# A change to a kernel

A Trainium2 kernel in Tile. Each change is traced through the code before it is run; then its result is given, and at the end why.

## The inputs

From the reference program:

~~~python
kernel_name = 'mk_gnn_ffn_d4_gnn_r16_bab3b4'
~~~

The reference program's inputs, by name, type and shape:

~~~text
x: float32 [625, 512]
src: int32 [20000]
dst: int32 [20000]
edge_attr_4: float32 [20000, 4]
edge_attr_8: float32 [20000, 8]
L0_gnn_W1: float32 [512, 512]
L0_gnn_b1: float32 [512]
L0_gnn_W2: float32 [512, 512]
L0_gnn_b2: float32 [512]
L0_ffn_Ws: float32 [512, 8]
L0_ffn_bs: float32 [8]
L0_ffn_W1: float32 [8, 512, 128]
L0_ffn_b1: float32 [8, 128]
L0_ffn_W2: float32 [8, 128, 512]
L0_ffn_b2: float32 [8, 512]
L1_gnn_W_up0: float32 [128, 128]
L1_gnn_W_up1: float32 [128, 128]
L1_gnn_W_mlp1: float32 [8, 64]
L1_gnn_W_mlp2: float32 [64, 64]
L1_gnn_W_mlp3: float32 [64, 64]
L1_gnn_W_mlp4: float32 [64, 512]
L1_gnn_W_out0: float32 [256, 128]
L1_gnn_W_out1: float32 [256, 128]
L1_ffn_W1: float32 [128, 512]
L1_ffn_b1: float32 [128]
L1_ffn_W2: float32 [128, 128]
L1_ffn_b2: float32 [128]
L1_ffn_W3: float32 [512, 128]
L1_ffn_b3: float32 [512]
L2_gnn_W: float32 [512, 1024]
L2_gnn_b: float32 [512]
L2_ffn_W_ih: float32 [4, 2048, 512]
L2_ffn_W_hh: float32 [4, 2048, 512]
L2_ffn_b_ih: float32 [4, 2048]
L2_ffn_b_hh: float32 [4, 2048]
L2_ffn_W_sel: float32 [4, 1536]
L2_ffn_b_sel: float32 [4]
L3_gnn_W_l: float32 [512, 512]
L3_gnn_b_l: float32 [512]
L3_gnn_W_r: float32 [512, 512]
L3_gnn_gamma: float32 [512]
L3_gnn_beta: float32 [512]
L3_ffn_w_q: float32 [512, 512]
L3_ffn_keys: float32 [8, 256, 2, 32]
L3_ffn_weight_down_embed: float32 [4096, 512]
L3_ffn_weight_up_embed: float32 [4096, 512]
~~~

## The kernel

This version passes the check below. Parts that the changes do not touch are left out, as marked.

~~~python
import math
from contextlib import ExitStack
import concourse.bass as bass
import concourse.tile as tile
from concourse import mybir
from concourse.bass import ds
from concourse.masks import make_identity
from concourse._compat import with_exitstack
F32 = mybir.dt.float32
BF16 = mybir.dt.bfloat16
F16 = mybir.dt.float16
I32 = mybir.dt.int32
U32 = mybir.dt.uint32
AF = mybir.ActivationFunctionType
ALU = mybir.AluOpType
AX = mybir.AxisListType
PSUM = bass.MemoryType.PSUM
DRAM = bass.MemoryType.DRAM
PE = mybir.EngineType.PE
DVE = mybir.EngineType.DVE
N = 625
D = 512
P = 125
NT = N // P
# ... lines 25 to 27 left out
EG = 4
NG = EJ // EG
# ... lines 30 to 32 left out
IGFO = [0, 2, 1, 3]
@with_exitstack
def kernel_body(ctx: ExitStack, tc: tile.TileContext, a: dict, out: bass.AP):
    nc = tc.nc
    keep = ctx.enter_context(tc.tile_pool(name="keep", bufs=1))
    dram = ctx.enter_context(tc.tile_pool(name="dram", bufs=1, space=DRAM))
    def rows_of(ap, n):
        return bass.AP(tensor=ap.tensor, offset=ap.offset, ap=[[0, P], [1, n]])
    x = keep.tile([P, NT, D], F32, name="x")
    nc.sync.dma_start(x, a["x"].rearrange("(t p) d -> p t d", p=P))
    ident = keep.tile([128, 128], F32, name="ident")
    make_identity(nc, ident)
    ones = keep.tile([128, 128], F32, name="ones")
# ... lines 46 to 52 stand in the diff
    icnt = keep.tile([P, NT], F32, name="icnt")
    def layernorm(pool, n, xs, nt):
        rows = xs.shape[0]
# ... lines 56 to 85 left out
    with tc.tile_pool(name="w0", bufs=1) as w0:
# ... lines 87 to 106 left out
        with tc.tile_pool(name="ab1", bufs=1) as ab1, tc.tile_pool(name="ab", bufs=4) as ab:
# ... lines 108 to 113 left out
            nc.gpsimd.iota(nodes, pattern=[[1, N]], base=0, channel_multiplier=0,
                           allow_small_or_imprecise_dtypes=True)
# ... lines 116 to 121 left out
                        hd = ab.tile([P, w], F16, name="hd")
# ... lines 123 to 131 left out
            pc = psum.tile([P, NT], F32, name="cnt")
# ... lines 133 to 149 left out
                    ps = psum.tile([P, D], F32, name="mm")
# ... lines 151 to 162 left out
                ps = psum.tile([P, P], F32, name="mm")
# ... lines 164 to 175 left out
                ps = psum.tile([P, 8], F32, name="cnt")
# ... lines 177 to 179 left out
                mx = l0w.tile([P, 1], F32, name="mx")
# ... lines 181 to 202 left out
                    ps = psum.tile([P, D], F32, name="mm")
# ... lines 204 to 209 left out
    with tc.tile_pool(name="l1", bufs=1) as l1:
# ... lines 211 to 231 left out
        nc.gpsimd.iota(nodes, pattern=[[1, N]], base=0, channel_multiplier=0,
                       allow_small_or_imprecise_dtypes=True)
# ... lines 234 to 248 left out
                ps = psum.tile([P, 4, 128], F32, name="mm")
# ... lines 250 to 272 left out
            fl = l1u.tile([1, 3, NT], F32, name="fl")
# ... lines 274 to 305 left out
        with tc.tile_pool(name="ed", bufs=1) as ed, \
# ... lines 307 to 321 left out
            with tc.tile_critical(), ExitStack() as sems:
                te, ac, ve, gp = nc.tensor, nc.scalar, nc.vector, nc.gpsimd
                h3w = h3T.rearrange("p g e -> p (g e)")
                def semaphore(name):
                    return sems.enter_context(nc.semaphore(f"l1_{name}"))
                def take(engine, sem, n):
                    engine.wait_ge(sem, n).then_inc(sem, -n)
# ... lines 329 to 340 left out
                    gp.inc_swdge_sem([g2d[v]], [16], mode="add")
# ... lines 342 to 438 left out
                def sums(i, v, n):
                    for k in range(2):
# ... lines 441 to 443 left out
                        mm.wait_op(d2p if k else a2p, n, "sem-ge").then_inc(p2d_s if k else p2a, 1)
                te.sem_inc(p2d_s, 2)
                te.sem_inc(p2a, 2)
                for i in range(NT):
# ... lines 448 to 477 left out
                    mm.then_inc(p2e, 1)
# ... lines 479 to 490 left out
                ps = psum.tile([P, 4, 128], F32, name="mm")
# ... lines 492 to 498 left out
    with tc.tile_pool(name="w2", bufs=1) as w2:
        whh = w2.tile([128, 4 * 8192], F32, name="whh")
        steps = N - 1
        dt = 1.0 / steps
        with tc.tile_pool(name="rk", bufs=1) as rk, tc.tile_pool(name="rkw", bufs=3) as rkw:
# ... lines 504 to 548 left out
            df, big = (rk.tile([128, steps], F32, name=n) for n in ("df", "big"))
            cnt = rk.tile([128, 1], F32, name="moved")
            flag = rk.tile([1, 1], I32, name="flag")
            with tc.tile_pool(name="rkps", bufs=1, space=PSUM) as psum:
                p2, p1 = ([psum.tile([128, 512], F32, name=f"{n}{i}") for i in range(3)]
                          for n in ("p2", "p1"))
                pf = psum.tile([1, 1], F32, name="pf")
                with tc.tile_critical(), ExitStack() as sems:
                    te, ac, ve = nc.tensor, nc.scalar, nc.vector
                    three = [PE, mybir.EngineType.Activation, DVE]
                    class Channel:
                        def __init__(self, name, reader):
                            self.sem = sems.enter_context(nc.semaphore(name))
                            self.reader, self.n = reader, 0
                        def mark(self, ins):
                            ins.then_inc(self.sem, 1)
                            self.n += 1
                            return self, self.n
                    def after(ins, token):
                        return ins.wait_op(token[0].sem, token[1], "sem-ge") if token else ins
                    def wait(engine, token):
                        return engine.wait_ge(token[0].sem, token[1])
# ... lines 571 to 579 left out
                    with nc.body("rk_sweep", valid_engines=three):
                        ready = [None] * 3
                        for old, new in ((vs[0], vs[1]), (vs[1], vs[0])):
# ... lines 583 to 589 left out
                            for s in range(4):
# ... lines 591 to 620 left out
                                elif s == 3:
# ... lines 622 to 629 left out
                                    for ch in chunks:
# ... lines 631 to 634 left out
                                        ready[ch] = d2a.mark(wait(ve, t))
                                if check and s == 0:
                                    dd = d2d.mark(after(ve.tensor_tensor(
                                        df, df, df, ALU.mult), dd))
                                elif check and s == 1:
                                    dd = d2p.mark(after(ve.scalar_tensor_tensor(
                                        big, big, 2.0 ** -40, df, ALU.max, ALU.is_lt,
                                        accum_out=cnt), dd))
# ... lines 643 to 646 left out
                        d2p.mark(wait(ve, dd))
                        ready = d2a.mark(wait(ve, dd))
                        for c in channels:
                            c.reader.wait_ge(c.sem, c.n).then_inc(c.sem, -c.n)
# ... lines 651 to 654 left out
            with tc.tile_pool(name="rkps2", bufs=2, space=PSUM) as psum:
# ... lines 656 to 663 left out
                nc.gpsimd.iota(tdt, pattern=[[1, N]], base=0, channel_multiplier=0,
                               allow_small_or_imprecise_dtypes=True)
                nc.vector.tensor_scalar(tdt, tdt, dt, None, ALU.mult)
                for t in range(NT):
                    ps = psum.tile([P, D], F32, name="mm")
# ... lines 669 to 671 left out
        with tc.tile_pool(name="l2", bufs=1) as l2, tc.tile_pool(name="l2w", bufs=2) as l2w, \
                tc.tile_pool(name="l2ps", bufs=2, space=PSUM) as psum:
            wT = l2.tile([128, 2 * NC, D], F32, name="wT")
            nc.sync.dma_start(wT, a["L2_gnn_WT"].rearrange("(c p) d -> p c d", p=128))
            br = l2.tile([1, D], F32, name="br")
            nc.sync.dma_start(br, a["L2_gnn_b"].unsqueeze(0))
            for s in range(4):
                nc.sync.dma_start(whh[:, s * 8192:(s + 1) * 8192], a["L2_ffn_W_hhT"][s])
            n = l2.tile([P, NT, D], F32, name="n")
            nT = l2.tile([128, NC, N], F32, name="nT")
            gT = l2.tile([128, NC, N], F32, name="gT")
# ... lines 683 to 697 stand in the diff
                    tc.tile_pool(name="gxps0", bufs=2, space=PSUM) as psum:
                n = gxn.tile([P, NT, D], F32, name="n")
                layernorm(gxn, n, x, NT)
                transposed(psum, nT, n)
            with tc.tile_pool(name="gxw", bufs=2) as gxw, \
                    tc.tile_pool(name="gxps", bufs=3, space=PSUM) as psum:
# ... lines 704 to 710 left out
                    ps = psum.tile([P, 4], F32, name="sel")
                    product(ps, [(nT[:, c, tok(t)], wsx[:, c, :]) for c in range(NC)])
                    nc.vector.tensor_tensor(lx[:, t, 0:4], ps, bsel, ALU.add)
                nc.sync.dma_start(xl.rearrange("(t p) s -> p t s", p=P), lx)
# ... lines 715 to 718 left out
                nc.vector.tensor_tensor(bi, bi, bh, ALU.add)
                for cb in range(16):
                    wih = gxw.tile([128, NC, 512], F32, name="wih")
# ... lines 722 to 728 stand in the diff
                            ps = psum.tile([128, w], F32, name="mm")
# ... lines 730 to 915 stand in the diff
        wr = l3.tile([128, NC, D], F32, name="wr")
        nc.sync.dma_start(wr, a["L3_gnn_W_rT"].rearrange("(c p) d -> p c d", p=128))
        bgb = l3.tile([128, 3, NC], F32, name="bgb")
        for i, name in enumerate(("b_l", "gamma", "beta")):
# ... lines 920 to 925 left out
        nc.sync.dma_start(wdT, a["L3_ffn_downT"].rearrange("(c p) k -> p c k", p=128))
        wu = l3.tile([128, 2, D], F32, name="wu")
# ... lines 928 to 935 stand in the diff
                    nc.tensor.transpose(ps[:, b, :], hall[:, tok(t), b], ident)
                xv = x[:, t, :].rearrange("p (j b q) -> p b j q", j=4, b=4)
# ... lines 938 to 943 stand in the diff
            layernorm(l3w, n, x, NT)
            transposed(psum, nT, n)
            aggregated(psum, gT, n)
            hT = l3g.tile([128, NC, N], F32, name="hT")
            st = l3g.tile([128, NC, 2, 6], F32, name="st")
            mv = l3g.tile([128, NC, 2], F32, name="mv")
# ... lines 950 to 971 left out
                ps = psum.tile([P, NC, 128], F32, name="mm")
# ... lines 973 to 976 left out
        with tc.tile_pool(name="pr", bufs=1) as pr, tc.tile_pool(name="prw", bufs=2) as prw, \
                tc.tile_pool(name="prps", bufs=2, space=PSUM) as psum:
# ... lines 979 to 990 left out
            for t in range(NT):
# ... lines 992 to 997 left out
                for h in range(8):
                    r0, hc = (h % 4) * 32, h // 4
# ... lines 1000 to 1061 left out
    whh = g["L2_ffn_W_hh"].reshape(4, 4, 4, 128, 4, 4, 32)[:, IGFO]
# ... lines 1063 to 1067 left out
    sel = g["L2_ffn_W_sel"]
    hc = np.zeros((128, 8, 8), sel.dtype)
# ... lines 1070 to 1092 left out
~~~

## The check

Each version is built for the chip and then run in the instruction-level simulator with its race detector on. The run must end, and the outputs must be finite and agree with the reference within bounds. A version can fail by a data race, a semaphore race, a deadlock, NaN or inf, wrong values, a read of memory that it has not written, or a refusal by the build. The simulator fills memory that was never written with NaN and refuses most reads of bytes that still belong to an earlier tile. Tile gives a tile its slot at its first write; tiles of one tag take their slots in the order in which the code first writes them, while other ready work may be reordered; a deadlock over slots is found when the kernel is built.

## Change 1, to the kernel above

~~~diff
--- before.py
+++ after.py
@@ -46,7 +46,10 @@
     nc.vector.memset(ones, 1.0)
     eps = keep.tile([128, 1], F32, name="eps")
     nc.vector.memset(eps, LN_EPS)
-    adj = keep.tile([P, NT, N], F32, name="adj")
+    adjm = keep.tile([128, NT * N], F32, name="adj")
+    adj = adjm[:P].rearrange("p (t n) -> p t n", t=NT)
+    adj_d = dram.tile([P, NT * N], F32, name="adj_d")
+    hall = adjm[:, 0:4 * N].rearrange("p (t b) -> p t b", b=4)
     src_i = keep.tile([P, EJ], I32, name="src_i")
     nc.sync.dma_start(src_i, a["srcT"])
     dst_f = keep.tile([P, EJ], F32, name="dst_f")
@@ -683,15 +686,15 @@
             layernorm(l2w, n, x, NT)
             transposed(psum, nT, n)
             aggregated(psum, gT, n)
+            nc.sync.dma_start(adj_d, adjm[:P])
             for t in range(NT):
                 ps = psum.tile([P, D], F32, name="mm")
                 product(ps, [(nT[:, c, tok(t)], wT[:, c, :]) for c in range(NC)]
                         + [(gT[:, c, tok(t)], wT[:, NC + c, :]) for c in range(NC)]
                         + [(ones[:1, :P], br)])
                 nc.vector.tensor_tensor(x[:, t, :], x[:, t, :], ps, ALU.add)
-        gx = dram.tile([128, 64, N], F32, name="gx")
+        gx = dram.tile([128, 16, N, 4], F32, name="gx")
         xl = dram.tile([N, 8], F32, name="xl")
-        hd = dram.tile([128, N, 4], F32, name="hd")
         with tc.tile_pool(name="gxk", bufs=1) as gxk:
             nT = gxk.tile([128, NC, N], F32, name="nT")
             with tc.tile_pool(name="gxn", bufs=1) as gxn, \
@@ -722,7 +725,7 @@
                     nc.sync.dma_start(
                         wih, a["L2_ffn_W_ihT"][:, cb * 512:(cb + 1) * 512].rearrange(
                             "(c p) q -> p c q", p=128))
-                    go = gxw.tile([128, 4, N], F32, name="go")
+                    go = gxw.tile([128, N, 4], F32, name="go")
                     for b in range(4):
                         col = bi[:, cb * 4 + b:cb * 4 + b + 1]
                         for o, w in HALVES:
@@ -730,186 +733,410 @@
                             product(ps, [(wih[:, c, b * 128:(b + 1) * 128], nT[:, c, o:o + w])
                                          for c in range(NC)])
                             if o == 0:
-                                nc.vector.tensor_scalar(go[:, b, o:o + w], ps, col, None, ALU.add)
+                                nc.vector.tensor_scalar(go[:, o:o + w, b], ps, col, None, ALU.add)
                             else:
-                                nc.scalar.activation(go[:, b, o:o + w], ps, AF.Identity, bias=col)
-                    nc.scalar.dma_start(gx[:, cb * 4:(cb + 1) * 4, :], go)
+                                nc.scalar.activation(go[:, o:o + w, b], ps, AF.Identity, bias=col)
+                    nc.scalar.dma_start(gx[:, cb], go)
+        M, LC, CH = 8, (N - 1) // 8, 6
         with tc.tile_pool(name="ls", bufs=1) as ls, \
                 tc.tile_pool(name="lsps", bufs=1, space=PSUM) as psum:
-            lu = 24
-            xb = ls.tile([128, 8 * (N - 1)], F32, name="xb")
-            nc.sync.dma_start(xb, bass.AP(tensor=xl.tensor, offset=xl.offset + 8,
-                                          ap=[[0, 128], [1, 8 * (N - 1)]]))
+            xr = ls.tile([128, 8 * LC], F32, name="xr")
+            nc.vector.memset(xr, 0.0)
+            nc.sync.dma_start(xr[0:M], bass.AP(tensor=xl.tensor, offset=xl.offset + 8,
+                                          ap=[[8 * LC, M], [1, 8 * LC]]))
             wsel = ls.tile([128, 8, 8], F32, name="wsel")
             nc.sync.dma_start(wsel, a["L2_ffn_W_selhc"])
-            ring = ls.tile([128, 64, 2 * lu], F32, name="ring")
-            hring = ls.tile([128, 2 * lu, 4], F32, name="hring")
-            cc = ls.tile([128, 9], F32, name="cc")
-            ff = ls.tile([128, 8], F32, name="ff")
+            ring = ls.tile([128, 2, 16, M, CH, 4], F32, name="ring")
+            seen = ls.tile([128, LC // CH, 2, 4 * M], F32, name="seen")
+            cc = ls.tile([128, 8 * M + 1], F32, name="cc")
+            cs = cc[:, 1:8 * M + 1].rearrange("p (k m two) -> p k m two", k=4, two=2)[:, :, :, 0]
+            ff = ls.tile([128, 8 * M], F32, name="ff")
             nc.vector.memset(ff, 0.0)
-            hc = ls.tile([128, 4], F32, name="hc")
+            hh = ls.tile([128, 4, 2 * M], F32, name="hh")
+            hm = ls.tile([128, 4, 4, 2 * M], F32, name="hm")
+            nc.vector.memset(hh, 0.0)
+            nc.vector.memset(hm, 0.0)
+            h = hh[:, :, 0:M]
             col = {n: ls.tile([128, w], F32, name=n) for n, w in
-                   (("tig", 256), ("tf", 128), ("to", 128), ("gig", 8), ("gf", 4), ("go", 4),
-                    ("si", 4), ("tg", 4), ("tc", 4), ("so", 4))}
-            mx = ls.tile([1, 8], F32, name="mx")
-            ix = ls.tile([1, 8], U32, name="ix")
-            pl = psum.tile([1, 512], F32, name="pl")
+                   (("tig", 256), ("tf", 128), ("to", 128), ("gig", 8 * M), ("gf", 4 * M),
+                    ("go", 4 * M), ("si", 4 * M), ("tg", 4 * M), ("tc", 4 * M), ("so", 4 * M))}
+            mbx = ls.tile([128, 4, 4, M], F32, name="mbx")
+            hot_m = ls.tile([128, M], F32, name="hot_m")
+            gm = ls.tile([128, 16, 4, M], F32, name="gm")
+            g2 = ls.tile([128, 2, 16 * M], F32, name="g2")
+            gs = ls.tile([128, 16 * M], F32, name="gs")
+            mx = ls.tile([M, 8], F32, name="mx")
+            ix = ls.tile([M, 8], U32, name="ix")
+            ix_f = ls.tile([M, 1], F32, name="ix_f")
+            md = ls.tile([M, 4, M], F32, name="md")
+            cnt = ls.tile([1, 8], F32, name="cnt")
+            nc.vector.memset(cnt, -1.0)
+            hx, hi = ls.tile([1, 8], F32, name="hx"), ls.tile([1, 8], U32, name="hi")
+            hi_f = ls.tile([1, 1], F32, name="hi_f")
+            fl = ls.tile([1, 8], I32, name="fl")
+            state = ls.tile([128, 2, 4, M], F32, name="state")
+            df = ls.tile([128, 2, 4 * M], F32, name="df")
+            big = ls.tile([128, 2, 4 * M], F32, name="big")
+            nc.vector.memset(big, 0.0)
+            moved = ls.tile([128, 1], F32, name="moved")
+            nc.vector.memset(moved, 1.0)
+            flag = ls.tile([1, 1], I32, name="flag")
+            cell = ls.tile([M, 4, M], F32, name="cell")
+            nc.gpsimd.iota(cell, pattern=[[1, 4], [0, M]], base=0, channel_multiplier=0,
+                           allow_small_or_imprecise_dtypes=True)
+            cell0 = ls.tile([1, 4], F32, name="cell0")
+            nc.gpsimd.iota(cell0, pattern=[[1, 4]], base=0, channel_multiplier=0,
+                           allow_small_or_imprecise_dtypes=True)
+            cell1 = ls.tile([1, 4], F32, name="cell1")
+            nc.gpsimd.iota(cell1, pattern=[[1, 4]], base=1, channel_multiplier=0,
+                           allow_small_or_imprecise_dtypes=True)
+            cold = ls.tile([1, 4], F32, name="cold")
+            nc.vector.tensor_scalar(cold, cell0, 0.0, None, ALU.is_gt)
+            nc.vector.tensor_tensor(cold, cold, cell1, ALU.mult)
+            pl = psum.tile([M, 8], F32, name="pl")
+            mb = psum.tile([128, 4, M], F32, name="mb")
+            pcnt = psum.tile([1, 1], F32, name="pcnt")
             pig = psum.tile([128, 512], F32, name="pig")
             pf = psum.tile([128, 512], F32, name="pf")
             po = psum.tile([128, 512], F32, name="po")
             for t in (pig, pf, po):
                 nc.vector.memset(t, 0.0)
-            g0 = ls.tile([128, 16], F32, name="g0")
-            nc.sync.dma_start(g0, gx[:, 0:16, 0])
-            nc.scalar.activation(col["si"], g0[:, 0:4], AF.Sigmoid)
-            nc.scalar.activation(col["tg"], g0[:, 4:8], AF.Tanh)
-            nc.vector.tensor_tensor(cc[:, 1:9:2], col["si"], col["tg"], ALU.mult)
-            nc.scalar.activation(col["tc"], cc[:, 1:9:2], AF.Tanh)
-            nc.scalar.activation(col["so"], g0[:, 12:16], AF.Sigmoid)
-            nc.vector.tensor_tensor(hc, col["so"], col["tc"], ALU.mult)
-            h0 = ls.tile([128, 4], F32, name="h0")
-            nc.vector.tensor_copy(h0, hc)
-            nc.sync.dma_start(hd[:, 0, :], h0)
+            g0 = ls.tile([128, 4, 4], F32, name="g0")
+            nc.sync.dma_start(g0, gx[:, 0:4, 0, :])
+            c0, h0 = ls.tile([128, 4], F32, name="c0"), ls.tile([128, 4], F32, name="h0")
+            s3 = [ls.tile([128, 4], F32, name=f"s3{i}") for i in range(3)]
+            nc.scalar.activation(s3[0], g0[:, 0, :], AF.Sigmoid)
+            nc.scalar.activation(s3[1], g0[:, 1, :], AF.Tanh)
+            nc.vector.tensor_tensor(c0, s3[0], s3[1], ALU.mult)
+            nc.scalar.activation(s3[1], c0, AF.Tanh)
+            nc.scalar.activation(s3[2], g0[:, 3, :], AF.Sigmoid)
+            nc.vector.tensor_tensor(h0, s3[1], s3[2], ALU.mult)
+            nc.vector.tensor_copy(hall[:, 0, :], h0)
+            nc.vector.tensor_copy(cs, c0.unsqueeze(2).to_broadcast([128, 4, M]))
+            nc.vector.tensor_copy(h, h0.unsqueeze(2).to_broadcast([128, 4, M]))
             with tc.tile_critical(), ExitStack() as sems:
                 def semaphore(name):
-                    return sems.enter_context(nc.semaphore(name))
-                p2d, d2a, a2d, d2d = (semaphore(n) for n in ("p2d", "d2a", "a2d", "d2d"))
-                d2p_h, d2p_s, a2p = (semaphore(n) for n in ("d2p_h", "d2p_s", "a2p"))
-                filled, freed = ([semaphore(f"{n}{i}") for i in range(2)]
-                                 for n in ("filled", "freed"))
+                    return sems.enter_context(nc.semaphore(f"ls_{name}"))
                 def take(engine, sem, n):
                     engine.wait_ge(sem, n).then_inc(sem, -n)
+                p2d, d2a, a2d, d2d, a2p, d2g, g2d, g2g = (semaphore(n) for n in (
+                    "p2d", "d2a", "a2d", "d2d", "a2p", "d2g", "g2d", "g2g"))
+                d2p_h, d2p_m, d2p_f, d2p_o = (semaphore(f"d2p_{n}") for n in "hmfo")
+                p2d_e, d2p_e, d2a_e, d2g_e, d2s_e = (semaphore(f"{n}_e") for n in (
+                    "p2d", "d2p", "d2a", "d2g", "d2s"))
+                freed, filled, landed, s2d_e = (semaphore(n) for n in (
+                    "freed", "filled", "landed", "s2d_e"))
+                def back(engine, go_on, half, first, second, end):
+                    if half == 0:
+                        engine.br_eq(go_on, 0, on_true=end, on_false=second)
+                    else:
+                        engine.br_ne(go_on, 0, on_true=first, on_false=end)
                 te = nc.tensor
-                at = te.alloc_register("lstm_at")
-                sel = te.alloc_register("lstm_sel")
-                def gates(c, dst, o, w, ks):
+                at, left, last_r, hot_r, go_on = (te.alloc_register(f"ls_{n}") for n in (
+                    "at", "left", "last", "hot", "go_on"))
+                in_c = [te.alloc_register(f"ls_in{c}") for c in range(4)]
+                only = [PE]
+                def gates(c, lhs, dst, o, w, ks, first, last):
+                    mms = []
                     for k in ks:
                         for j in range(4):
                             p0 = c * 8192 + (k * 4 + j) * 512 + o
-                            last = te.matmul(dst[32 * j:32 * j + 1, 0:w], hc[:, k:k + 1],
-                                             whh[:, p0:p0 + w], start=(k == 0), stop=(k == 3), tile_position=(0, 32 * j))
-                    return last
+                            mms.append(te.matmul(
+                                dst[32 * j:32 * j + 2 * M, 0:w], lhs[:, k, :], whh[:, p0:p0 + w],
+                                start=(first and k == 0), stop=(last and k == 3),
+                                tile_position=(0, 32 * j)))
+                    return mms
                 te.reg_mov(at, 0)
-                te.reg_mov(sel, 0)
-                only = [PE]
-                nc.br("lstm_begin1", engines=only)
+                te.reg_mov(left, CH)
+                te.reg_mov(hot_r, 0)
+                nc.br("ls_hot1", engines=only)
                 for c in range(1, 4):
-                    with nc.body(f"lstm_begin{c}", valid_engines=only):
-                        te.br_eq(sel, c, on_true=f"lstm_arm{c}",
-                                 on_false=f"lstm_begin{c + 1}" if c < 3 else "lstm_arm0")
+                    with nc.body(f"ls_hot{c}", valid_engines=only):
+                        te.br_eq(hot_r, c, on_true=f"ls_arm{c}",
+                                 on_false=f"ls_hot{c + 1}" if c < 3 else "ls_arm0")
                 for c in range(4):
-                    with nc.body(f"lstm_arm{c}", valid_engines=only):
-                        step = te.snap(at, min_val=0, max_val=8 * (N - 2))
-                        te.matmul(pl[0:1, 0:8], ident[:, 0:1], xb[:, ds(step, 8)], start=True,
-                                  stop=False)
+                    with nc.body(f"ls_arm{c}", valid_engines=only):
+                        step = te.snap(at, min_val=0, max_val=8 * (LC - 1))
+                        te.matmul(pl, ident[:, 0:M], xr[:, ds(step, 8)], start=True, stop=False)
                         for k in range(4):
-                            mm = te.matmul(pl[0:1, 0:8], cc[:, 2 * k + 1:2 * k + 2],
-                                           wsel[:, 4 + k, :], start=False, stop=False)
+                            mm = te.matmul(pl, cs[:, k, :], wsel[:, 4 + k, :], start=False,
+                                           stop=False)
                             if k == 0:
                                 mm.wait_op(a2p, 1, "sem-ge")
                         for k in range(4):
-                            mm = te.matmul(pl[0:1, 0:8], hc[:, k:k + 1], wsel[:, k, :],
-                                           start=False, stop=(k == 3))
+                            mm = te.matmul(pl, h[:, k, :], wsel[:, k, :], start=False,
+                                           stop=(k == 3))
                             if k == 0:
                                 mm.wait_op(d2p_h, 1, "sem-ge")
                         mm.then_inc(p2d, 1)
-                        gates(c, pig, 0, 256, range(3))
-                        te.reg_load(sel, ix[0:1, 0:1]).wait_op(d2p_s, 1, "sem-ge").then_inc(p2d, 1)
-                        te.br_ne(sel, c, on_true="lstm_other", on_false=f"lstm_go{c}")
-                    with nc.body(f"lstm_go{c}", valid_engines=only):
-                        gates(c, pig, 0, 256, (3,)).then_inc(p2d, 1)
-                        gates(c, pf, 256, 128, range(4)).then_inc(p2d, 1)
-                        gates(c, po, 384, 128, range(4)).then_inc(p2d, 1)
-                        take(te, d2p_s, 1)
-                        take(te, d2p_h, 1)
-                        take(te, a2p, 1)
-                        te.reg_add(at, at, 8)
-                        te.br_lt(at, 8 * (N - 1), on_true=f"lstm_arm{c}", on_false=f"lstm_out{c}")
-                    with nc.body(f"lstm_out{c}", valid_engines=only):
-                        te.br("lstm_end")
-                with nc.body("lstm_other", valid_engines=only):
-                    for j in range(4):
-                        te.matmul(pig[32 * j:32 * j + 1, 0:8], hc[:, 3:4], whh[:, 0:8],
-                                  start=False, stop=True, tile_position=(0, 32 * j))
-                    te.br_lt(sel, 2, on_true="lstm_01", on_false="lstm_23")
-                for lo in (0, 2):
-                    with nc.body(f"lstm_{lo}{lo + 1}", valid_engines=only):
-                        te.br_eq(sel, lo, on_true=f"lstm_to{lo}", on_false=f"lstm_to{lo + 1}")
-                    for c in (lo, lo + 1):
-                        with nc.body(f"lstm_to{c}", valid_engines=only):
-                            gates(c, pig, 0, 256, range(3))
-                            te.br(f"lstm_go{c}")
-                nc.switch_bb("lstm_end")
+                        gates(c, hh, pig, 0, 256, (0, 1), True, False)
+                        te.matmul(mb.rearrange("p c m -> p (c m)"), ones[0:M, :],
+                                  md.rearrange("p c m -> p (c m)"), start=True, stop=True).wait_op(
+                            d2p_m, 1, "sem-ge").then_inc(p2d, 1)
+                        gates(c, hh, pig, 0, 256, (2,), True, False)
+                        gates(c, hh, pf, 256, 128, range(3), True, False)
+                        te.reg_load(last_r, fl[0:1, 4:5]).wait_op(d2p_f, 1, "sem-ge")
+                        te.br_eq(last_r, 0, on_true=f"ls_alone{c}", on_false=f"ls_more{c}")
+                    with nc.body(f"ls_alone{c}", valid_engines=only):
+                        for dst, o, w, ks in ((pig, 0, 256, (3,)), (pf, 256, 128, (3,)),
+                                              (po, 384, 128, range(4))):
+                            gates(c, hh, dst, o, w, ks, True, True)[-1].then_inc(p2d, 1)
+                        te.br("ls_step")
+                    with nc.body(f"ls_more{c}", valid_engines=only):
+                        for dst, o, w, ks in ((pig, 0, 256, (3,)), (pf, 256, 128, (3,)),
+                                              (po, 384, 128, range(4))):
+                            gates(c, hh, dst, o, w, ks, True, False)
+                        for k in range(4):
+                            te.reg_load(in_c[k], fl[0:1, k:k + 1])
+                        te.wait_ge(d2p_o, 1)
+                        te.br("ls_if0")
+                for c in range(4):
+                    nxt = f"ls_if{c + 1}" if c < 3 else "ls_step"
+                    with nc.body(f"ls_if{c}", valid_engines=only):
+                        te.br_eq(in_c[c], 0, on_true=nxt, on_false=f"ls_which{c}")
+                    with nc.body(f"ls_which{c}", valid_engines=only):
+                        te.br_eq(in_c[c], last_r, on_true=f"ls_last{c}", on_false=f"ls_add{c}")
+                    with nc.body(f"ls_add{c}", valid_engines=only):
+                        for dst, o, w in ((pig, 0, 256), (pf, 256, 128), (po, 384, 128)):
+                            gates(c, hm[:, c], dst, o, w, range(4), False, False)
+                        te.br(nxt)
+                    with nc.body(f"ls_last{c}", valid_engines=only):
+                        for dst, o, w in ((pig, 0, 256), (pf, 256, 128), (po, 384, 128)):
+                            gates(c, hm[:, c], dst, o, w, range(4), False, True)[-1].then_inc(p2d, 1)
+                        te.br("ls_step")
+                with nc.body("ls_step", valid_engines=only):
+                    for sem in (d2p_h, d2p_m, d2p_f, d2p_o, a2p):
+                        take(te, sem, 1)
+                    te.reg_add(at, at, 8)
+                    te.reg_add(left, left, -1)
+                    te.br_ne(left, 0, on_true="ls_hot1", on_false="ls_chunk")
+                with nc.body("ls_chunk", valid_engines=only):
+                    te.matmul(pcnt, moved, ones[:, 0:1], start=True, stop=True).wait_op(
+                        d2p_e, 1, "sem-ge").then_inc(p2d_e, 1)
+                    te.reg_mov(left, CH)
+                    te.reg_load(go_on, flag[0:1, 0:1]).wait_op(d2p_e, 2, "sem-ge")
+                    te.reg_load(hot_r, hi[0:1, 0:1])
+                    take(te, d2p_e, 2)
+                    te.br_eq(go_on, 0, on_true="ls_end", on_false="ls_wrap")
+                with nc.body("ls_wrap", valid_engines=only):
+                    te.br_lt(at, 8 * LC, on_true="ls_hot1", on_false="ls_zero")
+                with nc.body("ls_zero", valid_engines=only):
+                    te.reg_mov(at, 0)
+                    te.br("ls_hot1")
+                nc.switch_bb("ls_end")
                 ve = nc.vector
-                own = ve.alloc_register("lstm_own")
+                hot_v, on_v, t_v, s_v, pass_v = (ve.alloc_register(f"ls_v{n}") for n in range(5))
+                only_v = [DVE]
+                hallv = hall[:, 1:N, :].rearrange("p (m r) b -> p r b m", m=M)
+                seenv = seen.rearrange("p k s n -> p (k s n)")
+                class Count:
+                    n = 0
+                def mark(ins):
+                    ins.then_inc(d2d, 1)
+                    Count.n += 1
+                    return Count.n
+                def after(ins, n, sem=None):
+                    return ins.wait_op(sem or d2d, n, "sem-ge")
+                def step(half, u):
+                    n = mark(after(ve.max(mx, pl), 5 * u + 1, p2d))
+                    n = mark(after(ve.max_index(ix, mx, pl), n))
+                    n = mark(after(ve.tensor_copy(ix_f, ix[:, 0:1]), n))
+                    after(ve.scalar_tensor_tensor(
+                        md, cell, ix_f, ident[0:M, 0:M].unsqueeze(1).to_broadcast([M, 4, M]),
+                        ALU.is_equal, ALU.mult), n).then_inc(d2p_m, 1)
+                    n = mark(after(ve.tensor_copy(
+                        mbx, mb.unsqueeze(2).to_broadcast([128, 4, 4, M])), 5 * u + 2, p2d))
+                    ve.wait_ge(d2d, n).then_inc(d2g, 1)
+                    n = mark(ve.tensor_reduce(cnt[:, 0:4], mbx[0:1, :, 0, :], AX.X, ALU.add))
+                    n = mark(after(ve.scalar_tensor_tensor(fl[:, 0:4], cnt[:, 0:4], 0.0, cold,
+                                                           ALU.is_gt, ALU.mult), n))
+                    after(ve.tensor_reduce(fl[:, 4:5], fl[:, 0:4], AX.X, ALU.max),
+                          n).then_inc(d2p_f, 1)
+                    ve.tensor_tensor(
+                        hm[:, :, :, M:2 * M], h.unsqueeze(1).to_broadcast([128, 4, 4, M]),
+                        mbx, ALU.mult).then_inc(d2p_o, 1)
+                    mark(ve.tensor_copy(hot_m, mbx.rearrange("p c g m -> p (c g m)")[:, ds(ve.snap(
+                        hot_v, min_val=0, max_val=3) * (4 * M), M)]))
+                    if u == CH - 1:
+                        n = mark(ve.max(hx, cnt))
+                        n = mark(after(ve.max_index(hi, hx, cnt), n))
+                        n = mark(after(ve.tensor_copy(hi_f, hi[:, 0:1]), n))
+                        mark(after(ve.scalar_tensor_tensor(cold, cell0, hi_f, cell1, ALU.not_equal,
+                                                           ALU.mult), n))
+                    def gate(name, acc, w, o, p):
+                        k = w // 32
+                        t, g = (col[f"{x}{name}"] for x in "tg")
+                        tv = t.rearrange("p (k r) -> p k r", r=32)
+                        hot = hot_m.bitcast(I32)
+                        n = mark(after(ve.transpose(t, acc[:, 0:w]), 5 * u + p, p2d))
+                        n = mark(after(ve.copy_predicated(
+                            tv[:, :, M:2 * M], hot.unsqueeze(1).to_broadcast([128, k, M]),
+                            tv[:, :, 0:M]), n))
+                        ins = ve.tensor_tensor(g.rearrange("p (k m) -> p k m", m=M),
+                                               tv[:, :, M:2 * M],
+                                               gs[:, o * M:(o + k) * M].rearrange(
+                                                   "p (k m) -> p k m", m=M), ALU.add)
+                        after(ins, n).then_inc(d2a, 1)
+                    ve.wait_ge(g2d, u + 1)
+                    gate("ig", pig, 256, 0, 3)
+                    gate("f", pf, 128, 8, 4)
+                    mark(after(ve.tensor_tensor(cc[:, 2:8 * M + 1:2], col["si"], col["tg"],
+                                                ALU.mult), 3 * u + 1, a2d))
+                    n = Count.n
+                    ve.wait_ge(d2d, n)
+                    after(ve.tensor_tensor_scan(cc[:, 0:8 * M], ff, cc[:, 1:8 * M + 1], 0.0,
+                                                ALU.mult, ALU.add), 3 * u + 2, a2d).then_inc(d2a, 1)
+                    gate("o", po, 128, 12, 5)
+                    flat = [col[x].rearrange("p (b m) -> p b m", m=M) for x in ("so", "tc")]
+                    after(ve.tensor_tensor(h, *flat, ALU.mult), 3 * u + 3, a2d).then_inc(d2p_h, 1)
+                    t = ve.snap(t_v, min_val=0, max_val=LC - CH)
+                    mark(ve.tensor_tensor(hallv[:, ds(t + u, 1)].rearrange("p r b m -> p (r b) m"),
+                                          *flat, ALU.mult))
                 ve.sem_inc(d2p_h, 1)
-                with ve.Fori(0, (N - 1) // (2 * lu)):
-                    for half in range(2):
-                        take(ve, filled[half], 32)
-                        with ve.Fori(half * lu, (half + 1) * lu) as r:
-                            ve.max(mx, pl[0:1, 0:8]).wait_op(p2d, 1, "sem-ge").then_inc(d2d, 1)
-                            ve.max_index(ix, mx, pl[0:1, 0:8]).wait_op(
-                                d2d, 1, "sem-ge").then_inc(d2p_s, 1)
-                            ve.reg_load(own, ix[0:1, 0:1]).wait_op(p2d, 2, "sem-ge")
-                            s = ve.snap(own, min_val=0, max_val=3)
-                            here = ring[:, :, ds(r, 1)].rearrange("p c r -> p (c r)")
-                            def gate(name, acc, w, o, p, d):
-                                t, g = col[f"t{name}"], col[f"g{name}"]
-                                ve.transpose(t, acc[:, 0:w]).wait_op(
-                                    p2d, p, "sem-ge").then_inc(d2d, 1)
-                                ve.tensor_tensor(g, t[:, 0:w:32], here[:, ds(s * 16 + o, w // 32)],
-                                                 ALU.add).wait_op(
-                                    d2d, d, "sem-ge").then_inc(d2a, 1)
-                            gate("ig", pig, 256, 0, 3, 2)
-                            ve.tensor_tensor(cc[:, 2:9:2], col["si"], col["tg"], ALU.mult).wait_op(
-                                a2d, 1, "sem-ge").then_inc(d2d, 1)
-                            gate("f", pf, 128, 8, 4, 4)
-                            ve.tensor_tensor_scan(cc[:, 0:8], ff, cc[:, 1:9], 0.0, ALU.mult,
-                                                  ALU.add).wait_op(
-                                a2d, 2, "sem-ge").then_inc(d2a, 1)
-                            gate("o", po, 128, 12, 5, 5)
-                            ve.tensor_tensor(hc, col["so"], col["tc"], ALU.mult).wait_op(
-                                a2d, 3, "sem-ge").then_inc(d2p_h, 1)
-                            ve.tensor_tensor(hring[:, ds(r, 1), :].rearrange("p r b -> p (r b)"),
-                                             col["so"], col["tc"], ALU.mult).then_inc(d2d, 1)
-                            take(ve, p2d, 5)
-                            take(ve, a2d, 3)
-                            take(ve, d2d, 6)
-                        ve.sem_inc(freed[half], 1)
+                for r, v in ((hot_v, 0), (t_v, 0), (s_v, 0), (pass_v, 0)):
+                    ve.reg_mov(r, v)
+                ve.reg_mov(on_v, 1)
+                ve.br_ne(on_v, 0, on_true="ls_v0", on_false="ls_vend")
+                for half in range(2):
+                    with nc.body(f"ls_v{half}", valid_engines=only_v):
+                        Count.n = 0
+                        for u in range(CH):
+                            step(half, u)
+                        steps_n = Count.n
+                        ve.wait_ge(d2d, steps_n).then_inc(d2d, -steps_n)
+                        take(ve, p2d, 5 * CH)
+                        take(ve, a2d, 3 * CH)
+                        take(ve, g2d, CH)
+                        ve.br_lt(pass_v, 1, on_true=f"ls_keep{half}", on_false=f"ls_same{half}")
+                    s0 = ve.snap(s_v, min_val=0, max_val=(LC // CH - 1) * 8 * M)
+                    old = seenv[:, ds(s0, 8 * M)].rearrange("p (s k m) -> p s k m", s=2, m=M)
+                    with nc.body(f"ls_same{half}", valid_engines=only_v):
+                        s0 = ve.snap(s_v, min_val=0, max_val=(LC // CH - 1) * 8 * M)
+                        old = seenv[:, ds(s0, 8 * M)].rearrange("p (s k m) -> p s k m", s=2, m=M)
+                        d4, b4 = (t.rearrange("p s (k m) -> p s k m", m=M) for t in (df, big))
+                        Count.n = 0
+                        mark(ve.tensor_tensor(d4[:, 0], h, old[:, 0], ALU.subtract))
+                        n = mark(ve.tensor_tensor(d4[:, 1], cs, old[:, 1], ALU.subtract))
+                        mark(ve.scalar_tensor_tensor(b4[:, 1], cs, 2.0 ** -40, cs, ALU.mult,
+                                                     ALU.mult))
+                        n = mark(after(ve.tensor_tensor(df, df, df, ALU.mult), n))
+                        n = mark(after(ve.scalar_tensor_tensor(
+                            df, big, 2.0 ** -40, df, ALU.max, ALU.is_lt, accum_out=moved), n))
+                        ve.wait_ge(d2d, n).then_inc(d2d, -n)
+                        ve.br(f"ls_keep{half}")
+                    with nc.body(f"ls_keep{half}", valid_engines=only_v):
+                        s0 = ve.snap(s_v, min_val=0, max_val=(LC // CH - 1) * 8 * M)
+                        old = seenv[:, ds(s0, 8 * M)].rearrange("p (s k m) -> p s k m", s=2, m=M)
+                        Count.n = 0
+                        mark(ve.tensor_copy(old[:, 0], h))
+                        n = mark(ve.tensor_copy(old[:, 1], cs))
+                        ve.wait_ge(d2d, n).then_inc(d2d, -n)
+                        ve.reg_add(t_v, t_v, CH)
+                        ve.reg_add(s_v, s_v, 8 * M)
+                        ve.br_lt(t_v, LC, on_true=f"ls_tell{half}", on_false=f"ls_pass{half}")
+                    with nc.body(f"ls_pass{half}", valid_engines=only_v):
+                        Count.n = 0
+                        for i, state_of in enumerate((h, cs)):
+                            n = mark(ve.tensor_copy(state[:, i], state_of))
+                        ve.wait_ge(d2d, n)
+                        for i, (state_of, first) in enumerate(((h, h0), (cs, c0))):
+                            mark(ve.tensor_copy(state_of[:, :, 1:M], state[:, i, :, 0:M - 1]))
+                            n = mark(ve.tensor_copy(state_of[:, :, 0:1], first.unsqueeze(2)))
+                        ve.wait_ge(d2d, n).then_inc(d2d, -n)
+                        ve.reg_mov(t_v, 0)
+                        ve.reg_mov(s_v, 0)
+                        ve.reg_add(pass_v, pass_v, 1)
+                        ve.br(f"ls_tell{half}")
+                    with nc.body(f"ls_tell{half}", valid_engines=only_v):
+                        ve.sem_inc(d2p_e, 1)
+                        take(ve, s2d_e, 1)
+                        ve.tensor_copy(flag, pcnt).wait_op(p2d_e, 1, "sem-ge").then_inc(d2d, 1)
+                        ve.wait_ge(d2d, 1).then_inc(d2p_e, 1)
+                        for sem in (d2a_e, d2g_e, d2s_e):
+                            ve.sem_inc(sem, 1)
+                        take(ve, d2d, 1)
+                        take(ve, p2d_e, 1)
+                        ve.reg_load(on_v, flag[0:1, 0:1])
+                        ve.reg_load(hot_v, hi[0:1, 0:1])
+                        back(ve, on_v, half, "ls_v0", "ls_v1", "ls_vend")
+                nc.switch_bb("ls_vend")
                 ac = nc.scalar
+                on_a = ac.alloc_register("ls_on_a")
+                only_a = [mybir.EngineType.Activation]
                 ac.sem_inc(a2p, 1)
-                with ac.Fori(0, N - 1):
-                    ac.activation(col["si"], col["gig"][:, 0:4], AF.Sigmoid).wait_op(
-                        d2a, 1, "sem-ge")
-                    ac.activation(col["tg"], col["gig"][:, 4:8], AF.Tanh).then_inc(a2d, 1)
-                    ac.activation(ff[:, 1:8:2], col["gf"], AF.Sigmoid).wait_op(
-                        d2a, 2, "sem-ge").then_inc(a2d, 1)
-                    ac.activation(col["tc"], cc[:, 1:9:2], AF.Tanh).wait_op(
-                        d2a, 3, "sem-ge").then_inc(a2p, 1)
-                    ac.activation(col["so"], col["go"], AF.Sigmoid).wait_op(
-                        d2a, 4, "sem-ge").then_inc(a2d, 1)
-                    take(ac, d2a, 4)
+                nc.br("ls_a", engines=only_a)
+                with nc.body("ls_a", valid_engines=only_a):
+                    for u in range(CH):
+                        ac.activation(col["si"], col["gig"][:, 0:4 * M], AF.Sigmoid).wait_op(
+                            d2a, 4 * u + 1, "sem-ge")
+                        ac.activation(col["tg"], col["gig"][:, 4 * M:8 * M], AF.Tanh).then_inc(
+                            a2d, 1)
+                        ac.activation(ff[:, 1:8 * M:2], col["gf"], AF.Sigmoid).wait_op(
+                            d2a, 4 * u + 2, "sem-ge").then_inc(a2d, 1)
+                        ac.activation(col["tc"], cc[:, 1:8 * M + 1:2], AF.Tanh).wait_op(
+                            d2a, 4 * u + 3, "sem-ge").then_inc(a2p, 1)
+                        ac.activation(col["so"], col["go"], AF.Sigmoid).wait_op(
+                            d2a, 4 * u + 4, "sem-ge").then_inc(a2d, 1)
+                    take(ac, d2a, 4 * CH)
+                    take(ac, d2a_e, 1)
+                    ac.reg_load(on_a, flag[0:1, 0:1])
+                    ac.br_ne(on_a, 0, on_true="ls_a", on_false="ls_aend")
+                nc.switch_bb("ls_aend")
+                gp = nc.gpsimd
+                on_g = gp.alloc_register("ls_on_g")
+                only_g = [mybir.EngineType.Pool]
+                gp.reg_mov(on_g, 1)
+                gp.br_ne(on_g, 0, on_true="ls_g0", on_false="ls_gend")
+                for half in range(2):
+                    with nc.body(f"ls_g{half}", valid_engines=only_g):
+                        take(gp, filled, 1)
+                        for u in range(CH):
+                            ins = gp.tensor_tensor(
+                                gm, ring[:, half, :, :, u, :].rearrange("p c m b -> p c b m"),
+                                mbx.rearrange("p c g m -> p (c g) m").unsqueeze(2).to_broadcast(
+                                    [128, 16, 4, M]), ALU.mult)
+                            ins.wait_op(d2g, u + 1, "sem-ge").then_inc(g2g, 1)
+                            gv = gm.rearrange("p (c g) b m -> p c (g b m)", c=4)
+                            gp.tensor_tensor(g2, gv[:, 0:2], gv[:, 2:4], ALU.add).wait_op(
+                                g2g, 2 * u + 1, "sem-ge").then_inc(g2g, 1)
+                            gp.tensor_tensor(gs, g2[:, 0], g2[:, 1], ALU.add).wait_op(
+                                g2g, 2 * u + 2, "sem-ge").then_inc(g2d, 1)
+                        gp.wait_ge(g2g, 2 * CH).then_inc(g2g, -2 * CH)
+                        gp.sem_inc(freed, 1)
+                        take(gp, d2g, CH)
+                        take(gp, d2g_e, 1)
+                        gp.reg_load(on_g, flag[0:1, 0:1])
+                        back(gp, on_g, half, "ls_g0", "ls_g1", "ls_gend")
+                nc.switch_bb("ls_gend")
                 sy = nc.sync
-                def fill(half, first):
-                    sy.dma_start(ring[:, :, half * lu:(half + 1) * lu],
-                                 gx[:, :, ds(first, lu)]).then_inc(filled[half], 16)
-                for half in range(2):
-                    fill(half, 1 + half * lu)
-                    sy.sem_inc(filled[half], 16)
-                with sy.Fori(0, N - 4 * lu, 2 * lu) as i:
-                    for half in range(2):
-                        take(sy, freed[half], 1)
-                        sy.dma_start(hd[:, ds(i + (1 + half * lu), lu), :],
-                                     hring[:, half * lu:(half + 1) * lu, :]).then_inc(
-                            filled[half], 16)
-                        fill(half, i + (1 + (half + 2) * lu))
-                for half in range(2):
-                    take(sy, freed[half], 1)
-                    sy.dma_start(hd[:, N - (2 - half) * lu:N - (1 - half) * lu, :],
-                                 hring[:, half * lu:(half + 1) * lu, :]).then_inc(
-                        filled[half], 16)
-                for half in range(2):
-                    take(sy, filled[half], 16)
+                on_s, next_s = sy.alloc_register("ls_on_s"), sy.alloc_register("ls_next_s")
+                only_s = [mybir.EngineType.SP]
+                gxv = gx[:, :, 1:N, :].rearrange("p c (m r) b -> p c m (r b)", m=M)
+                def fill(half, r):
+                    for c in range(16):
+                        sy.dma_start(ring[:, half, c].rearrange("p m r b -> p m (r b)"),
+                                     gxv[:, c, :, ds(r, 4 * CH)]).then_inc(landed, 16)
+                    take(sy, landed, 16 * 16)
+                    sy.sem_inc(filled, 1)
+                sy.sem_inc(s2d_e, 1)
+                fill(0, 0)
+                sy.reg_mov(next_s, 4 * CH)
+                sy.reg_mov(on_s, 1)
+                sy.br_ne(on_s, 0, on_true="ls_s1", on_false="ls_send")
+                for half in (1, 0):
+                    with nc.body(f"ls_s{half}", valid_engines=only_s):
+                        fill(half, sy.snap(next_s, min_val=0, max_val=4 * (LC - CH)))
+                        sy.reg_add(next_s, next_s, 4 * CH)
+                        sy.br_lt(next_s, 4 * LC, on_true=f"ls_sw{half}", on_false=f"ls_sz{half}")
+                    with nc.body(f"ls_sz{half}", valid_engines=only_s):
+                        sy.reg_mov(next_s, 0)
+                        sy.br(f"ls_sw{half}")
+                    with nc.body(f"ls_sw{half}", valid_engines=only_s):
+                        take(sy, freed, 1)
+                        take(sy, d2s_e, 1)
+                        sy.reg_load(on_s, flag[0:1, 0:1]).then_inc(s2d_e, 1)
+                        back(sy, on_s, 1 - half, "ls_s1", "ls_s0", "ls_send")
+                nc.switch_bb("ls_send")
     with tc.tile_pool(name="l3", bufs=1) as l3:
         wl = l3.tile([128, NC, D], F32, name="wl")
         nc.sync.dma_start(wl, a["L3_gnn_W_lT"].rearrange("(c p) d -> p c d", p=128))
@@ -928,8 +1155,6 @@
         nc.sync.dma_start(wu, a["L3_ffn_up"].rearrange("(c p) d -> p c d", p=128))
         with tc.tile_pool(name="l3g", bufs=1) as l3g, tc.tile_pool(name="l3w", bufs=2) as l3w, \
                 tc.tile_pool(name="l3ps", bufs=2, space=PSUM) as psum:
-            hall = l3g.tile([128, N, 4], F32, name="hall")
-            nc.sync.dma_start(hall, hd)
             for t in range(NT):
                 ps = psum.tile([P, 4, 128], F32, name="mm")
                 for b in range(4):
@@ -938,6 +1163,7 @@
                 pv = ps.rearrange("p b (j q) -> p b j q", j=4)
                 for b in range(4):
                     nc.vector.tensor_tensor(xv[:, b], xv[:, b], pv[:, b], ALU.add)
+            nc.sync.dma_start(adjm[:P], adj_d)
             n = l3g.tile([P, NT, D], F32, name="n")
             nT = l3g.tile([128, NC, N], F32, name="nT")
             gT = l3g.tile([128, NC, N], F32, name="gT")
~~~

### Trace

1. Hunks in order.
- `adj` becomes a view of `adjm` [128, 3125]. `hall` is a view of columns 0..2499, and `adj_d` is new in DRAM.
- `adj_d` is filled after the L2 `aggregated` call; `hd` goes.
- `gx` becomes [128, 16, N, 4] and `go` becomes [128, N, 4].
- The LSTM becomes M=8 chains of LC=78 steps, in 13 chunks of CH=6, repeated until nothing moves. It has new semaphores, six PSUM tiles, Pool work and a two-half `ring`.
- The L3 load of `hall` goes, and `adjm[:P]` is restored after the transposes.

2. Does sharing bytes between `adj` and `hall` lose data? `nc.sync.dma_start(adj_d, adjm[:P])` follows the last visible L2 use. `hall[:, 0, :]` is written later on the same tile, so Tile orders it. The 128-row view exceeds P=125, but the tile has 128 rows. The restore follows the `hall` transposes and precedes the L3 `aggregated`. Rows 1..624 of `hall` come from `hallv` with t+u from 0 to 72+5=77, eight chains each: 624 rows. Covered.

3. Layout of `gx`. The old index was `cb*4+b`, read as `s*16+o`, so cb = 4s+g. `gm` is [(c g), b, m]; adding over c gives `gs` in order (g b m). `gate` takes `gs[:, o*M:(o+k)*M]` with o=0, 8, 12 and k=8, 4, 4, the old offsets in blocks of M. Right.

4. Inputs. `xr` reads xl from offset 8 with stride 624: 8+8·624=5000=8N, in bounds. Rows 8..127 are zeroed first. `ident[:, 0:M]` therefore puts chain m on row m of `pl`.

5. Space. `ls` holds ring 24576, seen 3328, xr 2496, gm 2048, hm 1024, g2 1024 and about 7 KiB more: roughly 42 KB. In the same `w2`, `l2` holds wT 16384, n 10240, nT 10000 and gT 10000, about 46.6 KB, and already fits beside `whh`. PSUM needs six banks of eight.

6. Gate accumulation. `hh[:, k, :]` has 16 columns, h then zeros; output rows are 32j..32j+15. `start` is true only for k=0 of the hot cell, once per bank and quadrant. The later `(2,)` and `(3,)` groups pass `first=True`, but k≠0, so they add. Cold cells use `hm[:, c]`, zero then masked h, with start False. The PSUM page gives clear-by-quadrant behaviour in the Trainium skill; each gate tensor has its own bank, and the `mb` matmul lands in another. Rows 16..31 keep the memset zero, so the transpose reads no NaN.

7. Which cells are added? `cold` holds c+1 for c other than hot and 0 for hot; `fl[c]` is c+1 if used, and `fl[4]` the maximum. With hot 0 and cells {0, 2, 3}: fl=0,0,3,4 and last=4. `ls_add2` runs, then `ls_last3` stops and increments p2d three times. With last=0, `ls_alone` increments three times. Each step gives p2d five increments, matching waits 5u+1..5u+5 and `take(ve, p2d, 30)`. At u=5 `hi` and `cold` change together; `hot_r` and `hot_v` load `hi` in `ls_chunk` and `ls_tell`. Consistent.

8. Scan. `cc[:, 2:65:2]` and `cc[:, 1:65:2]` each hold 32 elements. `cc[:, 0:64]` from `cc[:, 1:65]` with ff zero at even places gives f·c+ig at odd places, in the old overlapping form.

9. Does `hm` read `h` before it lands? The write of `h` increments only d2p_h. The next step's `ve.max` waits on p2d, whose matmul follows one that waited on d2p_h. Ordered. For `ls_keep` after u=5, the marked `hall` multiply follows `h` on Vector, which the Trainium skill's PSUM page calls a strict FIFO queue, and `ve.wait_ge(d2d, steps_n)` waits for its completion.

10. Reuse of buffers. `mbx` is rewritten in step u+1 after `ve.wait_ge(g2d, u + 1)` in step u, so Pool has read it. `gs` is rewritten only after d2g u+2, past the gate adds confirmed through a2d. `tc` and `so` are read by the `hall` multiply; ScalarE rewrites them after d2a counts that Vector reaches only past a d2d wait covering that mark. `pl` is rewritten by PE before any wait in `ls_arm`; its readers precede `md`, whose d2p_m PE already took. `pig`, `pf` and `po` are rewritten after d2p_h, which follows all three transposes.

11. Can counts mix between chunks? ScalarE takes 24 from d2a, and Pool takes 6 from d2g, possibly after Vector's next increment: 7−6=1, which still counts the next one. Each has one waiting engine, whose take precedes its next wait. PE cannot add p2d early, because `ls_chunk` waits on d2p_e. d2p_e goes 1, then 2 only after p2d_e, then −2. d2p_o is also taken on the alone path by `ls_step`.

12. `flag` overwrite. Chunk n+1 writes `flag` after `take(ve, s2d_e, 1)`, with one initial credit, so SP's read of chunk n has happened. ScalarE and Pool read it before producing the a2d and g2d awaited in chunk n+1; PE before the next p2d. No stale read.

13. Ring fills. Fill(0), then body s1 fills half 1, takes freed for half 0, and s0 fills half 0. Sixteen DMAs add 256 to `landed` and one wait asks for 256, so partial counts cannot pass. `next_s` runs 0, 24, ..., 288, then 312 resets to 0. With 13 chunks the halves simply keep alternating. At the end one filled half stays unused; nobody waits on it.

14. Does stopping early give wrong values? `moved` stays 1 in pass 0, so pcnt=128. Later passes compare each chunk's end state with `seen`, fully written in pass 0. A match for all chains means the rest repeats the former pass, whose `hall` rows remain. Chain m starts from chain m−1's end; pass 7 is exact at worst. The squared tolerance 2^-40 is about 1e-6 on h.

15. Operands. Pool touches SBUF only, with three free dims. Vector has one PSUM tensor input per instruction. A stray `ve.snap(s_v, ...)` stands between bodies; its `old` is redefined inside each body before use, and what the builder emits there cannot be seen. The `reg_load` sources are 4-byte integers.

16. Weighing: every count and order followed closes. The riskiest new access is `hm` reading `h` with no direct wait, closed by `ve.max(mx, pl)` waiting on p2d behind d2p_h. Remaining doubt lies with the stray snap and builder checks of the new forms. The forecast is that the version should pass.

Verdict before the run: it passes the check (chance of passing: 73 in 100).

### Result

The version passed the check. It also gave the right result on a Trainium2 chip.

## Why change 1 passed

A near version failed with a data race:

~~~text
PsumBankConflict: PSUM bank conflict (core 0): Activation READ(mb_6709) and the earlier DVE READ(mb_6709) both use PSUM bank 1, partitions 0-31, and nothing orders them: the earlier instruction is DVE instruction #2497 and engine Activation is only synchronized with DVE instructions through #2492.
Prior Instruction I-7520 : DVE TensorCopy out=[dt.float32@hot_m_6678_set:[[8, 128], [1, 8]]] in=[dt.float32@mb_6709_set:R[DVE_tmp_14617][[32, 128], [1, 8]]]  update:S[ls_d2d]++1
Current Instruction I-7952 : ACT TensorCopy wait:S[ls_p2a]>=1 out=[dt.float32@mbx_6677_set:[[128, 128], [1, 128]]] in=[dt.float32@mb_6709_set:[[32, 128], [8, 4], [0, 4], [1, 8]]]  update:S[ls_a2g]++1
~~~

From that version to this one (the hunks that bear on the fault; 12 others are left out):

~~~diff
--- before.py
+++ after.py
@@ -869,23 +870,24 @@
                                 mm.wait_op(d2p_h, 1, "sem-ge")
                         mm.then_inc(p2d, 1)
-                        gates(c, hh, pig, 0, 256, (0, 1), True)
+                        gates(c, hh, pig, 0, 256, (0, 1), True, False)
                         te.matmul(mb.rearrange("p c m -> p (c m)"), ones[0:M, :],
                                   md.rearrange("p c m -> p (c m)"), start=True, stop=True).wait_op(
                             d2p_m, 1, "sem-ge").then_inc(p2d, 1)
-                        gates(c, hh, pig, 0, 256, (2, 3), True)[0].then_inc(p2a, 1)
-                        gates(c, hh, pf, 256, 128, range(4), True)
+                        gates(c, hh, pig, 0, 256, (2,), True, False)
+                        gates(c, hh, pf, 256, 128, range(3), True, False)
                         te.reg_load(last_r, fl[0:1, 4:5]).wait_op(d2p_f, 1, "sem-ge")
                         te.br_eq(last_r, 0, on_true=f"ls_alone{c}", on_false=f"ls_more{c}")
                     with nc.body(f"ls_alone{c}", valid_engines=only):
-                        mms = gates(c, hh, po, 384, 128, range(4), True)
-                        mms[0].then_inc(p2d, 2)
-                        mms[-1].then_inc(p2d, 1)
+                        for dst, o, w, ks in ((pig, 0, 256, (3,)), (pf, 256, 128, (3,)),
+                                              (po, 384, 128, range(4))):
+                            gates(c, hh, dst, o, w, ks, True, True)[-1].then_inc(p2d, 1)
                         te.br("ls_step")
                     with nc.body(f"ls_more{c}", valid_engines=only):
-                        gates(c, hh, po, 384, 128, range(4), True)
+                        for dst, o, w, ks in ((pig, 0, 256, (3,)), (pf, 256, 128, (3,)),
+                                              (po, 384, 128, range(4))):
+                            gates(c, hh, dst, o, w, ks, True, False)
                         for k in range(4):
                             te.reg_load(in_c[k], fl[0:1, k:k + 1])
-                        take(te, d2p_o, 1)
-                        te.sem_inc(d2p_o, 1)
+                        te.wait_ge(d2p_o, 1)
                         te.br("ls_if0")
                 for c in range(4):
@@ -943,6 +945,8 @@
                         md, cell, ix_f, ident[0:M, 0:M].unsqueeze(1).to_broadcast([M, 4, M]),
                         ALU.is_equal, ALU.mult), n).then_inc(d2p_m, 1)
-                    n = mark(after(ve.tensor_reduce(cnt[:, 0:4], mb[0:1], AX.X, ALU.add),
-                                   5 * u + 2, p2d))
+                    n = mark(after(ve.tensor_copy(
+                        mbx, mb.unsqueeze(2).to_broadcast([128, 4, 4, M])), 5 * u + 2, p2d))
+                    ve.wait_ge(d2d, n).then_inc(d2g, 1)
+                    n = mark(ve.tensor_reduce(cnt[:, 0:4], mbx[0:1, :, 0, :], AX.X, ALU.add))
                     n = mark(after(ve.scalar_tensor_tensor(fl[:, 0:4], cnt[:, 0:4], 0.0, cold,
                                                            ALU.is_gt, ALU.mult), n))
@@ -951,7 +955,7 @@
                     ve.tensor_tensor(
                         hm[:, :, :, M:2 * M], h.unsqueeze(1).to_broadcast([128, 4, 4, M]),
-                        mb.unsqueeze(2).to_broadcast([128, 4, 4, M]), ALU.mult).then_inc(d2p_o, 1)
-                    mark(ve.tensor_copy(hot_m, mb.rearrange("p c m -> p (c m)")[:, ds(ve.snap(
-                        hot_v, min_val=0, max_val=3) * M, M)]))
+                        mbx, ALU.mult).then_inc(d2p_o, 1)
+                    mark(ve.tensor_copy(hot_m, mbx.rearrange("p c g m -> p (c g m)")[:, ds(ve.snap(
+                        hot_v, min_val=0, max_val=3) * (4 * M), M)]))
                     if u == CH - 1:
                         n = mark(ve.max(hx, cnt))
@@ -1063,6 +1068,4 @@
                 with nc.body("ls_a", valid_engines=only_a):
                     for u in range(CH):
-                        ac.copy(mbx, mb.unsqueeze(2).to_broadcast([128, 4, 4, M])).wait_op(
-                            p2a, u + 1, "sem-ge").then_inc(a2g, 1)
                         ac.activation(col["si"], col["gig"][:, 0:4 * M], AF.Sigmoid).wait_op(
                             d2a, 4 * u + 1, "sem-ge")
@@ -1094,5 +1096,5 @@
                                 mbx.rearrange("p c g m -> p (c g) m").unsqueeze(2).to_broadcast(
                                     [128, 16, 4, M]), ALU.mult)
-                            ins.wait_op(a2g, u + 1, "sem-ge").then_inc(g2g, 1)
+                            ins.wait_op(d2g, u + 1, "sem-ge").then_inc(g2g, 1)
                             gv = gm.rearrange("p (c g) b m -> p c (g b m)", c=4)
                             gp.tensor_tensor(g2, gv[:, 0:2], gv[:, 2:4], ALU.add).wait_op(
~~~

The near version broke on PSUM tile `mb`, which PE writes and whose data Vector and Pool both need. Here Vector alone reads it: `ve.tensor_copy(mbx, mb.unsqueeze(2)...)` waits on p2d 5u+2, and `ve.wait_ge(d2d, n).then_inc(d2g, 1)` releases Pool only after the copy. The count, `hm` product and `hot_m` copy then read SBUF `mbx`. PE's next `mb` matmul waits on `d2p_m`, issued by Vector after that d2d wait.

In the near version ScalarE made the copy, `ac.copy(mbx, mb...)`, waiting only on `p2a`, which PE raised after the `mb` matmul. Vector meanwhile read `mb` for `cnt`, `hm` and `hot_m`. Both readers waited on PE, not on each other. The message names the pair: the ACT copy, `wait:S[ls_p2a]>=1`, and the DVE copy into `hot_m` (DVE #2497; ACT was ordered only through #2492), both reading bank 1, partitions 0-31. The wait `>=1` is `u + 1` at u=0, so the ACT copy is the first of a chunk; the step of the DVE copy is not printed.

The deciding rule is on the PSUM skill page: two engines on one bank and quadrant at once collide, reads against reads included. The message enforces it. The near version on a chip: not run. The other printed edits, such as the `last` flag, are not tied to this message.

The trace in hindsight. The forecast was right. Steps 7 and 9 to 13 carried it by closing the semaphore counts and orders; step 10 came nearest, with `mbx` rewritten only after `ve.wait_ge(g2d, u + 1)`. Recounted: 5·6=30, 4·6=24, 16·16=256, 4·78=312, 8+8·624=5000.

The gap is `mb`: step 6 only places it in another bank, and no step asks which engines read it, so the near version's risk was not closed. Step 16 ranks `hm` reading `h` as riskiest instead.

Step 9's `ls_keep` close infers the order of completion from a strict FIFO queue; the page states the queue, not that Vector instructions complete in that order. Step 2 rests on left-out lines and step 15 on unseen builder behaviour for the snap; the pass settles that the build accepts it and the check finds no fault there.

To carry over. When a change lets several engines use one PSUM tile, list every reading engine as well as the writer: two engines whose reads are ordered only after the same matmul are not ordered with each other, and a shared bank and quadrant needs one reading engine or an order between the engines, such as a semaphore.
